# A change to a kernel

A Trainium2 kernel in raw Bass for eight cores. Each change is traced through the code before it is run; then its result is given, and at the end why.

## The inputs

From the reference program:

~~~python
kernel_name = 'mk_vit_tower_postln_d1_tok_img256_r4_b70ae5'
~~~

The reference program's inputs, by name, type and shape, before any split over the cores:

~~~text
x: float32 [128, 64, 64, 3]
L0_tok_fc0_w: float32 [3, 32]
L0_tok_fc0_b: float32 [32]
L0_tok_sw0: float32 [32, 32, 20, 20]
L0_tok_cw0: float32 [32, 32]
L0_tok_cb0: float32 [32]
L0_tok_sw1: float32 [32, 32, 20, 20]
L0_tok_cw1: float32 [32, 32]
L0_tok_cb1: float32 [32]
L0_tok_sw2: float32 [32, 32, 20, 20]
L0_tok_cw2: float32 [32, 32]
L0_tok_cb2: float32 [32]
L0_tok_sw3: float32 [32, 32, 20, 20]
L0_tok_cw3: float32 [32, 32]
L0_tok_cb3: float32 [32]
L0_tok_fc1_w: float32 [32, 64]
L0_tok_fc1_b: float32 [64]
L0_tok_fc2_w: float32 [64, 1]
L0_tok_fc2_b: float32 [1]
L0_attn_Wk: float32 [64, 64]
L0_attn_Wv: float32 [64, 64]
L0_attn_Wr: float32 [64, 64]
L0_attn_Wo: float32 [64, 64]
L0_attn_Wk_ffn: float32 [64, 256]
L0_attn_Wv_ffn: float32 [256, 64]
L0_attn_Wr_ffn: float32 [64, 64]
L0_attn_g1: float32 [64]
L0_attn_b1: float32 [64]
L0_attn_g2: float32 [64]
L0_attn_b2: float32 [64]
L0_attn_spatial_decay: float32 [64]
L0_attn_spatial_first: float32 [64]
L0_ffn_W1: float32 [64, 256]
L0_ffn_b1: float32 [256]
L0_ffn_Wg: float32 [256, 8]
L0_ffn_bg: float32 [8]
L0_ffn_Wd: float32 [8, 256, 64]
L0_ffn_bd: float32 [8, 64]
~~~

## The kernel

This version passes the check below. Parts that the changes do not touch are left out, as marked.

~~~python
from contextlib import ExitStack
import numpy as np
import concourse.bass as bass
from concourse import mybir
F32 = mybir.dt.float32
ALU = mybir.AluOpType
ACT = mybir.ActivationFunctionType
AX = mybir.AxisListType
B, HW, CH, MODES, LAYERS = 128, 64, 32, 20, 4
G = 16
CORES = B // G
PAIRS, QUADS = G // 2, G // 4
J = 4
OCTS = PAIRS // J
OCT = 2 * HW * HW
KR = 2 * MODES
HID, E = 256, 8
T64, CT = HW, HW
TOK, TILES = G * HW // 2, G * HW // 128
TAIL_W = (("ident", 128), ("wk", 128), ("wv", 128), ("wr", 128), ("wo", 128), ("wr_f", 128), ("wk_f", 2 * HID), ("w1", 2 * HID),
          ("wv_f", 2 * CT), ("wg", 2 * E), ("wd", 2 * E * CT), ("b1m", 2), ("bd", TOK), ("bg", TILES * E), ("rank", TILES * E),
          ("g1", 1), ("b1", 1), ("g2", 1), ("b2", 1), ("decay", 1), ("first", 1), ("eps", 1))
TAIL_WORDS = sum(words for name, words in TAIL_W)
NEG = -1e38
FC2_COLS = 15 + 32
FC = 128 + FC2_COLS
W_MODES = list(range(0, MODES, 2)) + list(range(1, MODES, 2))
def dft_tables():
# ... lines 29 to 36 left out
    for i in range(2):
        over_h[i, :, 0, 0], over_h[i, :, 0, 1] = cos, -sin
        over_h[i, :, 1, 0], over_h[i, :, 1, 1] = sin, cos
        rows = back_h[64 * i:64 * i + KR].reshape(4, 2, 5, 2, 2, 4, 8)
        c6, s6 = (a.T.reshape(4, 5, 4, 2, 8).transpose(0, 1, 3, 2, 4) for a in (cos, sin))
        rows[:, 0, :, :, 0], rows[:, 1, :, :, 0] = c6, -s6
        rows[:, 0, :, :, 1], rows[:, 1, :, :, 1] = s6, c6
        back_w[64 * i:64 * i + MODES, i], back_w[64 * i + 32:64 * i + 32 + MODES, i] = (twice * cos.T)[W_MODES], (-twice * sin.T)[W_MODES]
    for i in range(J):
        for odd in range(2):
            over_w[i, :, odd, 0, :, i // 2, i % 2], over_w[i, :, odd, 1, :, i // 2, i % 2] = cos[:32, odd::2], -sin[:32, odd::2]
    return {"t_over_w": over_w.reshape(128, J * KR), "t_over_h": over_h.reshape(128, 2 * KR),
# ... lines 49 to 51 left out
            "t_bias": np.concatenate([np.eye(128), np.tile(np.arange(128) % CH == 24, (128, 1))], axis=1)}
def build(nc, t, out):
    with ExitStack() as ctx:
        def sem(name):
            return ctx.enter_context(nc.semaphore(name))
        MODE_WORDS = CH // 2 * KR * G + 2 * 5 * MODES * CH
        fc0_w = ctx.enter_context(nc.sbuf_tensor("fc0_parts", [128, 256], F32))[:, :]
        WORDS = 53208 - 256 - MODE_WORDS
        arena = ctx.enter_context(nc.sbuf_tensor("arena", [128, WORDS], F32))
        with nc.sbuf_tensor("modes", [128, MODE_WORDS], F32) as modes:
            pass
        parts = ctx.enter_context(nc.sbuf_tensor("parts", [128, MODE_WORDS], F32))
        ps = ctx.enter_context(nc.psum_tensor("ps", [128, 8, 512], F32))
        top = [0]
        def take(n):
            top[0] += n
            assert top[0] <= WORDS, top
            return arena[:, top[0] - n:top[0]]
# ... lines 70 to 75 left out
        TW = 4096
        T = [take(TW), take(TW)]
        XT = take(4096)
        GEL = ([T[i // 4][:, 1024 * (i % 4):1024 * (i % 4) + 1024] for i in range(8)]
# ... lines 80 to 82 left out
        Z = arena[:, top[0] - 8192:top[0]]
        Y = modes[:, 0:CH // 2 * KR * G]
        VW = MODES * CH
        V = [T[0][:, VW * g:VW * g + VW] for g in range(5)] + [Y[:, 8192 + VW * g:8192 + VW * g + VW] for g in range(3)]
        ZS = [Y[:, 0:8192], Z]
        SW = 5 * 8 * CH
        stage = take(SW)
        SF = 5 * MODES * CH
        S = modes[:, MODE_WORDS - 2 * SF:MODE_WORDS - SF]
        W = [take(8 * 128) for a in range(5)] + [T[1][:, a * 1024:(a + 1) * 1024] for a in range(4)] + [T[0][:, 2560:3584]]
        W_ALL = arena[:, top[0] - 5 * 1024:top[0]]
# ... lines 94 to 97 left out
        XQ = MODE_WORDS - SF
# ... lines 99 to 103 left out
        SLOTS = 4
# ... lines 105 to 108 left out
        NCONST = 4
        consts, biases_loaded, quads_loaded, layer_w = (sem(n) for n in ("consts", "biases_loaded", "quads_loaded", "layer_w"))
        gated = sem("gated")
        xin_loaded = [sem(f"xin_loaded{i}") for i in range(SLOTS)]
        fc0_loaded, fc0_summed, fc0_negated, bias_sb, bias_ps, ones_loaded = (
            sem(n) for n in ("fc0_loaded", "fc0_summed", "fc0_negated", "bias_sb", "bias_ps", "ones_loaded"))
        xq_ready, fold0_ps, x0_ps, x0_dve, idle_ready = (sem(n) for n in ("xq_ready", "fold0_ps", "x0_ps", "x0_dve", "idle_ready"))
        x_ready = sem("x_ready")
        halves_sb, halves_dve, t_sb, y_ps, y_sb = (sem(n) for n in ("halves_sb", "halves_dve", "t_sb", "y_ps", "y_sb"))
        f2_ps, xt_sb = sem("f2_ps"), sem("xt_sb")
        staged, w_spread, a_spread = [sem(f"staged{i}") for i in range(3)], sem("w_spread"), sem("a_spread")
        mix_ps, s_sb = sem("mix_ps"), sem("s_sb")
        v_loaded, v_first = [sem(f"v_loaded{i}") for i in range(PAIRS)], sem("v_first")
        z_ps, z_dve, o_ps = sem("z_ps"), sem("z_dve"), sem("o_ps")
        fc_loaded = sem("fc_loaded")
        fc1_ps, g_sb, fc2_ps, ht_sb = (sem(n) for n in ("fc1_ps", "g_sb", "fc2_ps", "ht_sb"))
        tp_ps, c_ps = sem("tp_ps"), sem("c_ps")
        tail_loaded, stored, dve_step, var_in, std_in = (sem(n) for n in ("tail_loaded", "stored", "dve_step", "var_in", "std_in"))
        ln_in, hT_sb, kvr_ps, y_in, wo_ps = sem("ln_in"), sem("hT_sb"), sem("kvr_ps"), sem("y_in"), sem("wo_ps")
        kf_ps, r2_ps, relu_sb, kk_sb, vf_ps = sem("kf_ps"), sem("r2_ps"), sem("relu_sb"), sem("kk_sb"), sem("vf_ps")
        w1_ps, hid_sb, hid_lo_sb, wd_split, lg_ps = (sem(n) for n in ("w1_ps", "hid_sb", "hid_lo_sb", "wd_split", "lg_ps"))
        prod_sb, ex_ps, gates_in, gT_ps, gT_sb = sem("prod_sb"), sem("ex_ps"), sem("gates_in"), sem("gT_ps"), sem("gT_sb")
        bd_ps, bd_sb, v_in, sig_sb, scan_in = sem("bd_ps"), sem("bd_sb"), sem("v_in"), sem("sig_sb"), sem("scan_in")
        top_in, past_in, p_in, exp_sb, logits_in = sem("top_in"), sem("past_in"), sem("p_in"), sem("exp_sb"), sem("logits_in")
        centred, summed, prod_act, new_v_in = sem("centred"), sem("summed"), sem("prod_act"), sem("new_v_in")
        pool_y, x1_in, hx_in, out_ready = sem("pool_y"), sem("x1_in"), sem("hx_in"), sem("out_ready")
        block = ctx.enter_context(nc.Block())
        def bank(i):
            return ps[:, i, :]
        Y_RING, F2_PAIRS, S_RING, Z_PAIRS = (4, 5, 6, 7), (0, 2), (4, 5, 6, 7), (4, 6)
        OUT_PAIRS, LAST_PAIRS = (0, 2) * 6 + (4, 6, 0, 2), (0, 2) * 8
        UNITS = ((0, 0, 0), (0, 1, 0), (0, 2, 0), (0, 0, 1), (0, 3, 0), (0, 1, 1), (1, 0, 0), (0, 2, 1),
                 (1, 1, 0), (0, 3, 1), (1, 2, 0), (1, 0, 1), (1, 3, 0), (1, 1, 1), (1, 2, 1), (1, 3, 1))
        HID_RING, EX_RING, TP_BANKS = (0, 1, 2, 4), (3, 5, 6), ((0, 7), (6, 0), (6, 0))
        WARM_FIRST, WARM_SECOND = 3, 4
        WARM = (4, 0, 11, 3, 1, 4, 1, 1)
        FC_ORDER = tuple(range(0, 12, 2)) + tuple(range(1, 12, 2)) + tuple(range(12, 32))
        FC1_PAIRS, FC2_BANK = (4, 6) * 3 + (0, 2) + (4, 6, 2) * 8, 0
        def fc_block(n):
            return G * (n % 2) + n // 2
        def r(ap):
            return ap.bitcast(mybir.dt.float32r)
        def out_pair(l, n):
            return (LAST_PAIRS if l == LAYERS - 1 else OUT_PAIRS)[n]
        def bank8(i):
            return ps[:, i, :].rearrange("p (h w) -> p h w", h=8)
        def load_x(eng):
            for s in range(SLOTS):
                src = t["x"][s // 2, :, 2048 * (s % 2):2048 * (s % 2) + 2048].rearrange("p (q f) -> q p f", q=4)
                eng.dma_start(xq[:, 512 * s:512 * s + 512], src).then_inc(xin_loaded[s], 16)
        def x0_half(s, i, half):
            h0 = 32 * (s % 2) + 16 * half
            return x[:, s // 2 * OCT:(s // 2 + 1) * OCT].rearrange("p (h i w) -> p i h w", h=HW, i=2)[:, i, h0:h0 + 16, :]
        def x0_psum(g, half):
            b = X0_BANKS[g] + 2 * half
            return ps[:, b:b + 2, :].rearrange("p b (h w) -> p (b h) w", w=HW)
        def xcols(c, i):
            o, k = divmod(c, 8)
            return x[:, o * OCT:(o + 1) * OCT].rearrange("p (h i w) -> p i h w", h=HW, i=2)[:, i, 8 * k:8 * k + 8, :]
        ACT_SPREADS = {7: 4, 12: 6}
        POOL_SPREADS = {n: i + 1 for i, n in enumerate(n for n in range(15) if n not in ACT_SPREADS)}
        def x_rows(l, u, hh):
            last = max(n for n, (o, k, i) in enumerate(UNITS) if (o, i) == divmod(u, 2) and k // 2 == hh)
            return (l - 1) * 32 + 24 + 2 * (last + 1)
        FOLDS = [(u, hh) for u in range(2) for hh in range(2)] + [(u, hh) for hh in range(2) for u in (2, 3)]
        TURNS = (0, 1, 2, 3, 4, 6, 5, 7)
        DVE_FOLDS = (12, 13)
        def half_sums(eng, ops, l, q, done):
            e, odd = l * 16 + q, q % 2
            u, hh = FOLDS[q // 2]
            if q >= 6:
                eng.wait_ge(t_sb, l * 16 + 2 * TURNS.index((q - 6) // 2) + q % 2 + 1)
            else:
                eng.wait_ge(t_sb, l * 16)
            eng.wait_ge(x_ready, x_rows(l, u, hh))
            src = x[:, u // 2 * OCT:(u // 2 + 1) * OCT].rearrange(
                "p (h i v w) -> p i v h w", h=HW, i=2, v=2)[:, u % 2, :, 32 * hh:32 * hh + 32, :]
            ops.tensor_tensor(halves[e % 6].rearrange("p (h w) -> p h w", w=32), src[:, 0], src[:, 1],
                              ALU.subtract if odd else ALU.add).then_inc(done, 1)
        def spread(n, by_act=False):
            tt, a = divmod(n, 5)
            Q = 4 if tt < 2 else 2
# ... lines 191 to 200 left out
        def s_part(s, tt, a):
            return s[:, a * 640:a * 640 + 640].rearrange("p (o y) -> p o y", o=CH)[:, :, 8 * tt:min(8 * tt + 8, MODES)]
        def z_pair(n):
            return Z_PAIRS[n % 2]
        def z_turn(n):
            g, oh = divmod(n, 2)
            j0 = 4 * (g // 2 % 2) + g % 2
            dst = ZS[g // 4].rearrange("p (h j o e) -> p j o h e", h=16, j=8, e=2)
            return dst[:, j0:j0 + 3:2, 16 * oh:16 * oh + 16], ps[:, z_pair(n):z_pair(n) + 2, :]
        def load_v(eng, g, c0=0, c1=VW, loaded=None, sides=(0, 1)):
            for kk in sides:
                p0 = 4 * (g // 2) + 2 * kk + g % 2
                src = S[p0:p0 + 113:16, :].rearrange("p (a f) -> p a f", a=5)[:, :, c0:c1]
                eng.dma_start(V[g][64 * kk:64 * kk + KR, c0:c1], src).then_inc(loaded or v_loaded[g], 16)
        tail_w = W_ALL[:, 0:TAIL_WORDS]
        c0, cut = 0, {}
        for name, words in TAIL_W:
            cut[name] = tail_w[:, c0:c0 + words]
            c0 += words
        bufs = [x[:, TOK * i:TOK * i + TOK] for i in range(2 * G)]
        (dev, hT, decay_t, v_sb, r_sb, top_now, carry_e, new_e, past_e, now_e,
         past_p, now_v, den, x1, hx, r2_sb, vf_sb, moe, res) = bufs[:19]
        new_v = moe
        kk, hid = x[:, 19 * TOK:23 * TOK], x[:, 23 * TOK:27 * TOK]
        o_all, q_all, p_all = (x[:, 27 * TOK + (TOK + 8) * i:27 * TOK + (TOK + 8) * i + TOK + 1] for i in range(3))
        hid_hi, hid_lo, wd_hi, wd_lo = (parts[:, i:i + n] for i, n in ((0, 2048), (2048, 2048), (MODE_WORDS - SF, 1024), (MODE_WORDS - SF + 1024, 1024)))
        PROD, POOL_SUMS = (E + 1) * CT, TILES - 2
        ACT_PRODUCTS = (3, 6)
        prod = [Z[:, PROD * k:PROD * k + PROD] for k in range(TILES)]
        prod_all = Z[:, 0:PROD * TILES]
        stats = [Z[:, PROD * TILES + 64 * i:PROD * TILES + 64 * i + 64] for i in range(9)]
        bn, mv, rstd = stats[0][:, 0:6 * TILES], stats[1][:, 0:2 * TILES], stats[2][:, 0:TILES]
        lg, gate, pmax, psum_e = stats[3], stats[4], stats[5][:, 0:TILES], stats[6][:, 0:TILES]
        spare, exps = stats[7], stats[8]
        gT = Z[:, PROD * TILES + 640:PROD * TILES + 768]
        def starts(ap):
            return ap.rearrange("p (q t) -> p q t", t=T64)[:, :, 0:1]
        def by_row(ap):
            return ap.rearrange("p (m h) -> p h m", h=4)
        def by_tile(ap):
            return ap.rearrange("p (h m) -> p h m", h=4)
        def part(ap, h):
            return ap[:, 128 * h:128 * h + 128]
        def products(n):
            acts = len([m for m in ACT_PRODUCTS if m <= n])
            return (prod_act, acts) if n in ACT_PRODUCTS else (prod_sb, n + 1 - acts)
        def gated_tile(n):
            return 2 * (n % 4) + n // 4
        def tail_tensor(pe):
            mm = nc.tensor.matmul
            def keep_warm(n):
                for _ in range(n):
                    mm(bank(3), cut["ident"], cut["wd"][:, 0:TOK], start=True, stop=True)
            def turn(i, src):
                for h in range(4):
                    pe.wait_ge(ln_in, 2 * i + h // 2 + 1)
                    ins = nc.tensor.transpose(part(bank(TP_BANKS[i][h // 2]), h % 2), part(src, h), cut["ident"])
                    if h % 2:
                        ins.then_inc(tp_ps, 1)
            def hidden(w, filled):
                for i in range(2):
                    for m in range(2):
                        c = HID * i + 128 * m
                        mm(bank(HID_RING[2 * i + m]), cut[w][:, c:c + 128], hT, start=True, stop=True).then_inc(filled, 1)
            pe.wait_ge(tail_loaded, 16)
            keep_warm(WARM[0])
            turn(0, dev)
            keep_warm(WARM[1])
            pe.wait_ge(hT_sb, 2)
            for b, w in ((1, "wk"), (2, "wv"), (4, "wr")):
                mm(bank(b), cut[w], hT, start=True, stop=True).then_inc(kvr_ps, 1)
            keep_warm(WARM[2])
            pe.wait_ge(y_in, 1)
            for h in range(4):
                mm(part(bank(5), h), by_row(past_p)[:, h], cut["wo"], start=True, stop=True).then_inc(wo_ps, 1)
            keep_warm(WARM[3])
            turn(1, dev)
            keep_warm(WARM[4])
            pe.wait_ge(hT_sb, 4)
            hidden("wk_f", kf_ps)
            for h in range(4):
                mm(part(bank(7), h), part(hT, h), cut["wr_f"], start=True, stop=True).then_inc(r2_ps, 1)
            for i in range(2):
                pe.wait_ge(kk_sb, 2 * i + 2)
                for h in range(4):
                    for m in range(2):
                        c = 64 * (2 * h + i)
                        f = TOK * (2 * i + m)
                        ins = mm(bank(5)[:, c:c + 64], part(kk[:, f:f + TOK], h), cut["wv_f"][:, 64 * m:64 * m + 64],
                                 start=m == 0, stop=m == 1)
            ins.then_inc(vf_ps, 1)
            keep_warm(WARM[5])
            turn(2, dev)
            keep_warm(WARM[6])
            pe.wait_ge(hT_sb, 6)
            hidden("w1", w1_ps)
            keep_warm(WARM[7])
            for i in range(2):
                pe.wait_ge(hid_sb, 2 * i + 2)
                for h in range(4):
                    for m in range(2):
                        k, f = 2 * h + i, TOK * (2 * i + m)
                        ins = mm(bank(7)[:, E * k:E * k + E], part(hid[:, f:f + TOK], h), cut["wg"][:, E * m:E * m + E],
                                 start=m == 0, stop=m == 1)
            ins.then_inc(lg_ps, 1)
            pe.wait_ge(wd_split, 4)
            for n in range(TILES):
                i, h = divmod(n, 4)
                pe.wait_ge(hid_lo_sb, 2 * i + 2)
                if n >= 3:
                    pe.wait_ge(*products(n - 3))
                o = bank(EX_RING[n % 3])
                for m in range(2):
                    f, w = TOK * (2 * i + m), slice(TOK * m, TOK * m + TOK)
                    hi, lo = (r(part(a[:, f:f + TOK], h)) for a in (hid_hi, hid_lo))
                    mm(o, hi, r(wd_hi[:, w]), start=m == 0, stop=False)
                    mm(o, hi, r(wd_lo[:, w]), start=False, stop=False)
                    ins = mm(o, lo, r(wd_hi[:, w]), start=False, stop=m == 1)
                ins.then_inc(ex_ps, 1)
                if n == 1:
                    pe.wait_ge(gates_in, 1)
                    nc.tensor.transpose(bank(0)[0:64, 0:128], gate, cut["ident"]).then_inc(gT_ps, 1)
                    mm(bank(1), cut["ident"], dev, start=True, stop=False)
                    pe.wait_ge(gT_sb, 1)
                    mm(bank(1), gT[0:64, :], cut["bd"][0:64, :], start=False, stop=True).then_inc(bd_ps, 1)
        def tail_scalar(act):
            tables = [0]
            def table(f):
                nc.scalar.activation(spare[:, tables[0]:tables[0] + 1], cut["eps"], f)
                tables[0] += 1
            def norm(i):
                act.wait_ge(var_in, i + 1)
                nc.scalar.activation(rstd, mv.rearrange("p (k s) -> p k s", s=2)[:, :, 1], ACT.Sqrt,
                                     bias=cut["eps"]).then_inc(std_in, 1)
            def turned(i, dst, gain=1.0, bias=0.0):
                for k in range(2):
                    act.wait_ge(tp_ps, 2 * i + k + 1)
                    src = bank(TP_BANKS[i][k])[:, 0:256].rearrange("p (h m) -> p h m", h=2)
                    nc.scalar.activation(dst[:, 2 * k:2 * k + 2], src, ACT.Identity, scale=gain, bias=bias).then_inc(hT_sb, 1)
            act.wait_ge(tail_loaded, 16)
            table(ACT.Sqrt)
            norm(0)
            table(ACT.Exp)
            turned(0, by_row(hT), cut["g1"], cut["b1"])
            act.wait_ge(kvr_ps, 2)
            nc.scalar.activation(v_sb, bank(2), ACT.Identity).then_inc(v_in, 1)
            for i, ap in enumerate((carry_e, new_e, now_e)):
                act.wait_ge(scan_in, i + 1)
                nc.scalar.activation(ap, ap, ACT.Exp).then_inc(exp_sb, 1)
            act.wait_ge(past_in, 1)
            nc.scalar.activation(past_e, past_e, ACT.Exp).then_inc(exp_sb, 1)
# ... lines 352 to 355 left out
            table(ACT.Sigmoid)
            turned(1, by_tile(hT), cut["g2"], cut["b2"])
            for f in range(4):
                act.wait_ge(kf_ps, f + 1)
                nc.scalar.activation(kk[:, TOK * f:TOK * f + TOK], bank(HID_RING[f]), ACT.Relu).then_inc(relu_sb, 1)
            act.wait_ge(r2_ps, 4)
            nc.scalar.activation(r2_sb, bank(7), ACT.Sigmoid).then_inc(sig_sb, 1)
# ... lines 363 to 366 left out
            for f in range(4):
                act.wait_ge(w1_ps, f + 1)
                nc.scalar.activation(hid[:, TOK * f:TOK * f + TOK], bank(HID_RING[f]), ACT.Gelu,
                                     bias=cut["b1m"][:, f % 2:f % 2 + 1]).then_inc(hid_sb, 1)
            table(ACT.Exp)
            act.wait_ge(logits_in, 1)
            nc.scalar.activation(exps, lg, ACT.Exp).then_inc(exp_sb, 1)
            table(ACT.Sqrt)
            act.wait_ge(bd_ps, 1)
            nc.scalar.activation(prod_all.rearrange("p (k e c) -> p k e c", k=TILES, c=CT)[:, :, 0],
                                 bank(1).rearrange("p (k c) -> p k c", c=CT), ACT.Identity).then_inc(bd_sb, 1)
            for n in ACT_PRODUCTS:
                k = gated_tile(n)
                act.wait_ge(ex_ps, n + 1)
                act.wait_ge(gates_in, 1)
                for e in range(E):
                    ins = nc.scalar.mul(prod[k][:, CT * (e + 1):CT * (e + 2)], bank(EX_RING[n % 3])[:, CT * e:CT * e + CT],
                                        gate[:, E * k + e:E * k + e + 1])
                ins.then_inc(prod_act, 1)
            norm(3)
        def tail_gpsimd(pool):
            pool.wait_ge(tail_loaded, 16)
            pool.wait_ge(o_ps, LAYERS * 32)
            for m in range(2):
                w = slice(TOK * m, TOK * m + TOK)
                nc.gpsimd.tensor_tensor(r(wd_hi[:, w]), cut["wd"][:, w], zero.to_broadcast([128, TOK]),
                                        ALU.add).then_inc(wd_split, 1)
                pool.wait_ge(wd_split, 2 * m + 1)
                nc.gpsimd.tensor_tensor(r(wd_lo[:, w]), cut["wd"][:, w], wd_hi[:, w], ALU.subtract).then_inc(wd_split, 1)
            pool.wait_ge(v_in, 1)
            pool.wait_ge(exp_sb, 2)
# ... lines 398 to 405 left out
            pool.wait_ge(pool_y, 2)
            nc.gpsimd.tensor_tensor(past_p, past_p, now_v, ALU.add).then_inc(pool_y, 1)
            pool.wait_ge(pool_y, 3)
            pool.wait_ge(sig_sb, 1)
            nc.gpsimd.tensor_tensor(past_p, past_p, r_sb, ALU.mult).then_inc(pool_y, 1)
            pool.wait_ge(x1_in, 1)
            nc.gpsimd.tensor_tensor(hx, ht, x1, ALU.add).then_inc(hx_in, 1)
            for n in range(POOL_SUMS):
                k = gated_tile(n)
                pool.wait_ge(*products(n))
                lower, upper = (prod[k][:, c:c + E // 2 * CT] for c in (CT, CT + E // 2 * CT))
                nc.gpsimd.tensor_tensor(lower, lower, upper, ALU.add).then_inc(summed, 1)
        def tail_vector(dve):
            steps, norms = [0], [0]
            def step(ins):
                steps[0] += 1
                ins.then_inc(dve_step, 1)
                dve.wait_ge(dve_step, steps[0])
            tt, stt = nc.vector.tensor_tensor, nc.vector.scalar_tensor_tensor
            reduce = nc.vector.tensor_reduce
            def tile(ap, k):
                return ap[:, CT * k:CT * k + CT]
            def moments(src, k):
                return nc.vector.bn_stats(bn[:, 6 * k:6 * k + 6], tile(src, k))
            def aggregate(k):
                return nc.vector.bn_aggr(mv[:, 2 * k:2 * k + 2], bn[:, 6 * k:6 * k + 6])
            def tiles(ap):
                return ap.rearrange("p (k c) -> p k c", c=CT)
            def normalise(src, dst, done):
                norms[0] += 1
                dve.wait_ge(var_in, norms[0])
                means = mv.rearrange("p (k s) -> p k s", s=2)[:, :, 0:1]
                tt(tiles(dst), tiles(src), means.to_broadcast([128, TILES, CT]), ALU.subtract).then_inc(centred, 1)
                dve.wait_ge(std_in, norms[0])
                step(nc.vector.reciprocal(rstd, rstd))
                dve.wait_ge(centred, norms[0])
                for i in range(2):
                    half, k = dst[:, TOK // 2 * i:TOK // 2 * (i + 1)], slice(TILES // 2 * i, TILES // 2 * (i + 1))
                    scale = rstd[:, k].rearrange("p (k o) -> p k o", o=1).to_broadcast([128, TILES // 2, CT])
                    tt(tiles(half), tiles(half), scale, ALU.mult).then_inc(done, 1)
            def layer_norm(src, dst, done):
                for k in range(TILES):
                    ins = moments(src, k)
                step(ins)
                for k in range(TILES):
                    ins = aggregate(k)
                ins.then_inc(var_in, 1)
                normalise(src, dst, done)
            layer_norm(ht, dev, ln_in)
            dve.wait_ge(tail_loaded, 16)
            nc.vector.memset(o_all[:, 0:1], NEG)
            nc.vector.memset(q_all[:, 0:1], 0.0)
            nc.vector.memset(p_all[:, 0:1], 0.0)
            nc.vector.tensor_scalar(cut["first"], cut["first"], 1.0 / T64, None, ALU.mult)
            step(nc.vector.tensor_scalar(cut["decay"], cut["decay"], 1.0 / T64, None, ALU.mult))
            step(nc.vector.tensor_copy(decay_t, cut["decay"].to_broadcast([128, TOK])))
            step(nc.vector.memset(starts(decay_t), NEG))
            k_ps = bank(1)
            o_prev, o_now = o_all[:, 0:TOK], o_all[:, 1:TOK + 1]
            dve.wait_ge(kvr_ps, 1)
            step(nc.vector.tensor_tensor_scan(o_now, decay_t, k_ps, NEG, ALU.add, ALU.max))
            step(stt(carry_e, o_prev, cut["decay"], o_now, ALU.add, ALU.subtract))
            nc.vector.memset(starts(carry_e), NEG).then_inc(scan_in, 1)
            tt(new_e, k_ps, o_now, ALU.subtract).then_inc(scan_in, 1)
            dve.wait_ge(scan_in, 2)
            step(nc.vector.memset(starts(o_prev), NEG))
            stt(top_now, k_ps, cut["first"], o_prev, ALU.add, ALU.max).then_inc(top_in, 1)
            dve.wait_ge(top_in, 1)
            stt(now_e, k_ps, cut["first"], top_now, ALU.add, ALU.subtract).then_inc(scan_in, 1)
            dve.wait_ge(exp_sb, 2)
            step(nc.vector.tensor_tensor_scan(q_all[:, 1:TOK + 1], carry_e, new_e, 0.0, ALU.mult, ALU.add))
            nc.vector.memset(starts(q_all[:, 0:TOK]), 0.0)
            dve.wait_ge(new_v_in, 1)
            step(nc.vector.tensor_tensor_scan(p_all[:, 1:TOK + 1], carry_e, new_v, 0.0, ALU.mult, ALU.add))
            nc.vector.memset(starts(p_all[:, 0:TOK]), 0.0).then_inc(p_in, 1)
            dve.wait_ge(exp_sb, 4)
            step(tt(den, past_e, q_all[:, 0:TOK], ALU.mult))
            step(tt(den, den, now_e, ALU.add))
            step(nc.vector.reciprocal(den, den))
            dve.wait_ge(pool_y, 4)
            tt(past_p, past_p, den, ALU.mult).then_inc(y_in, 1)
            dve.wait_ge(wo_ps, 4)
            tt(x1, ht, bank(5), ALU.add).then_inc(x1_in, 1)
            dve.wait_ge(x1_in, 1)
            layer_norm(x1, dev, ln_in)
            for f in range(4):
                dve.wait_ge(relu_sb, f + 1)
                k = kk[:, TOK * f:TOK * f + TOK]
                tt(k, k, k, ALU.mult).then_inc(kk_sb, 1)
            dve.wait_ge(vf_ps, 1)
            dve.wait_ge(sig_sb, 2)
            step(tt(vf_sb, r2_sb, bank(5), ALU.mult))
            dve.wait_ge(hx_in, 1)
            step(tt(x1, hx, vf_sb, ALU.add))
            layer_norm(x1, dev, ln_in)
            for f in range(4):
                c = slice(TOK * f, TOK * f + TOK)
                dve.wait_ge(hid_sb, f + 1)
                step(nc.vector.tensor_copy(r(hid_hi[:, c]), hid[:, c]))
                tt(r(hid_lo[:, c]), hid[:, c], hid_hi[:, c], ALU.subtract).then_inc(hid_lo_sb, 1)
            def te(ap):
                return ap.rearrange("p (k e) -> p k e", e=E)
            def over_e(ap):
                return ap.rearrange("p (k o) -> p k o", o=1).to_broadcast([128, TILES, E])
            dve.wait_ge(lg_ps, 1)
            step(tt(lg, bank(7)[:, 0:E * TILES], cut["bg"], ALU.add))
            step(reduce(pmax, te(lg), AX.X, ALU.max))
            tt(te(lg), te(lg), over_e(pmax), ALU.subtract).then_inc(logits_in, 1)
            dve.wait_ge(logits_in, 1)
            step(stt(gate, lg, 0.0, cut["rank"], ALU.is_equal, ALU.mult))
            step(reduce(pmax, te(gate), AX.X, ALU.max))
            step(tt(te(gate), te(gate), over_e(pmax), ALU.is_equal))
            dve.wait_ge(exp_sb, 5)
            step(reduce(psum_e, te(exps), AX.X, ALU.add))
            step(nc.vector.reciprocal(psum_e, psum_e))
            tt(te(gate), te(gate), over_e(psum_e), ALU.mult).then_inc(gates_in, 1)
            dve.wait_ge(gates_in, 1)
            def product(n):
                k = gated_tile(n)
                dve.wait_ge(ex_ps, n + 1)
                tt(prod[k][:, CT:PROD].rearrange("p (e c) -> p e c", e=E), bank(EX_RING[n % 3]).rearrange("p (e c) -> p e c", e=E),
                   gate[:, E * k:E * k + E].rearrange("p (e o) -> p e o", o=1).to_broadcast([128, E, CT]),
                   ALU.mult).then_inc(prod_sb, 1)
            def expert_sum(n):
                k = gated_tile(n)
                dve.wait_ge(bd_sb, 1)
                if n < POOL_SUMS:
                    dve.wait_ge(summed, n + 1)
                else:
                    dve.wait_ge(*products(n))
                m = 1 + (E // 2 if n < POOL_SUMS else E)
                step(reduce(tile(moe, k), prod[k][:, 0:CT * m].rearrange("p (e c) -> p c e", e=m), AX.X, ALU.add))
                step(moments(moe, k))
                return aggregate(k)
            product(0)
            dve.wait_ge(gT_ps, 1)
            nc.vector.tensor_copy(gT[0:64, :], bank(0)[0:64, 0:128]).then_inc(gT_sb, 1)
            product(1)
            for n in range(2, TILES):
                if n not in ACT_PRODUCTS:
                    product(n)
                expert_sum(n - 2)
            expert_sum(TILES - 2)
            expert_sum(TILES - 1).then_inc(var_in, 1)
            normalise(moe, res, out_ready)
        @block.gpsimd
        def _(pool):
            pool.dma_start(quads, t["t_quads"]).then_inc(quads_loaded, 16)
            nc.gpsimd.memset(zero, 0.0).then_inc(gated, 1)
            pool.wait_ge(gated, 1)
            def fold(l, quarters):
                for q in quarters:
                    half_sums(pool, nc.gpsimd, l, q, halves_sb)
            pool.wait_ge(quads_loaded, 16)
            pool.wait_ge(staged[0], 16)
            for n in range(5):
                spread(n)
            for l in range(LAYERS):
                pool.wait_ge(staged[1], l * 16 + 16)
                pool.wait_ge(y_ps, l * 32 + 32)
                for n in (5, 6, 8, 9):
                    spread(n)
                pool.wait_ge(staged[2], l * 16 + 16)
                for n in (10, 11, 13, 14):
                    pool.wait_ge(mix_ps, l * 15 + n - 9)
                    spread(n)
                if l + 1 < LAYERS:
                    pool.wait_ge(staged[0], l * 16 + 32)
                    for n in range(5):
                        spread(n)
                    pool.wait_ge(v_first, 32 * (l + 1))
                    for g in range(PAIRS):
                        pool.wait_ge(v_loaded[g], 32 * (l + 1))
                    fold(l + 1, [q for q in range(16) if q not in DVE_FOLDS])
            tail_gpsimd(pool)
        @block.sync
        def _(sp):
            load_x(sp)
            for dst, name in ((over_w, "t_over_w"), (over_h, "t_over_h"),
                              (back_h, "t_back_h"), (back_w, "t_back_w")):
                sp.dma_start(dst, t[name]).then_inc(consts, 16)
            sp.dma_start(stage, t["sw"][0, 0:128]).then_inc(staged[0], 16)
            sp.wait_ge(w_spread, 5)
            sp.dma_start(stage, t["sw"][0, 128:256]).then_inc(staged[1], 16)
            for l in range(LAYERS):
                if l:
                    sp.wait_ge(x_ready, l * 32 + 24)
                sp.dma_start(cwb, t["cwb"][l]).then_inc(layer_w, 16)
                sp.wait_ge(w_spread, l * 13 + 9)
                sp.wait_ge(a_spread, l * 6 + 4)
                sp.dma_start(stage[0:64, :], t["sw"][l, 256:320]).then_inc(staged[2], 16)
                sp.wait_ge(s_sb, l * 15 + 15)
                load_v(sp, 0, 0, VW // 2, v_first, sides=(0,))
                load_v(sp, 0, VW // 2, VW, sides=(0,))
                load_v(sp, 1, sides=(0,))
                for g in range(2, PAIRS):
                    load_v(sp, g)
                sp.wait_ge(w_spread, l * 13 + 13)
                if l + 1 < LAYERS:
                    sp.wait_ge(a_spread, l * 6 + 6)
                    sp.dma_start(stage, t["sw"][l + 1, 0:128]).then_inc(staged[0], 16)
                    sp.wait_ge(w_spread, l * 13 + 18)
                    sp.dma_start(stage, t["sw"][l + 1, 128:256]).then_inc(staged[1], 16)
            sp.wait_ge(mix_ps, LAYERS * 15)
            sp.dma_start(tail_w, t["tail_w"]).then_inc(tail_loaded, 16)
            sp.wait_ge(v_first, 32 * LAYERS)
            for g in range(PAIRS):
                sp.wait_ge(v_loaded[g], 32 * LAYERS)
            sp.dma_start(fc_raw, t["fc_w"]).then_inc(fc_loaded, 16)
            for i in range(2):
                sp.dma_start(fc2_w[1][64 * i:64 * i + 64, :], t["fc_w"][64 - 64 * i:128 - 64 * i, 128:FC]).then_inc(fc_loaded, 16)
            for i in range(2):
                c = slice(TOK // 2 * i, TOK // 2 * (i + 1))
                sp.wait_ge(out_ready, i + 1)
                sp.dma_start(out[:, c], res[:, c]).then_inc(stored, 16)
            sp.wait_ge(stored, 32)
        @block.tensor
        def _(pe):
            mm = nc.tensor.matmul
            pe.wait_ge(idle_ready, 1)
            for n in range(WARM_FIRST):
                mm(bank(1), idle[:, 0:128], idle, start=True, stop=True)
            pe.wait_ge(bias_sb, 1)
            for i in range(2):
                m = mm(bank(2)[:, 128 * i:128 * i + 128], bias_t[:, 128:256], bias_rows, start=True, stop=True)
            m.then_inc(bias_ps, 1)
            for n in range(WARM_SECOND):
                mm(bank(1), idle[:, 0:128], idle, start=True, stop=True)
            pe.wait_ge(fc0_negated, 1)
            def fold0(g):
                s, i = FOLD0[g]
                pe.wait_ge(xq_ready, s + 1)
                for odd in range(2):
                    for v in range(2):
                        for q in range(4):
                            rows = slice(32 * q, 32 * q + 32)
                            o = bank(FOLD0_BANKS[g] + q)[:, 256 * odd:256 * odd + 256].rearrange("p (h w) -> p h w", w=32)
                            w = (fc0_n if odd and v else fc0_w)[rows, 128 * i:128 * i + 128]
                            src = xq[rows, 512 * s:512 * s + 512].rearrange("p (h v w) -> p v h w", v=2, w=32)[:, v]
                            m = mm(o, w, src, start=v == 0, stop=v == 1)
                m.then_inc(fold0_ps, 1)
            def x0(g):
                s, i = X0_ORDER[g]
                for q in range(4):
                    rows = slice(32 * q, 32 * q + 32)
                    m = mm(bank(X0_BANKS[g] + q), fc0_w[rows, 128 * i:128 * i + 128], xq[rows, 512 * s:512 * s + 512],
                           start=True, stop=True)
                m.then_inc(x0_ps, 1)
            def fc1(k):
# ... lines 655 to 660 left out
                for j in range(4):
                    for e in (2 * k, 2 * k + 1):
                        rows, a, c0 = slice(32 * j, 32 * j + 32), (j + e) % 2, 512 * fc_block(FC_ORDER[e])
                        ins = mm(bank(FC1_PAIRS[e] + j // 2)[64 * a:64 * a + 64, :], fc1_w[rows, 64 * (j % 2):64 * (j % 2) + 64],
                                 x[rows, c0:c0 + 512], start=True, stop=True)
                ins.then_inc(fc1_ps, 1)
            def fc2(b):
                pe.wait_ge(g_sb, max(FC_ORDER.index(2 * b), FC_ORDER.index(2 * b + 1)) + 1)
                for half in range(2):
                    for v in (2 * b, 2 * b + 1):
                        e, q = FC_ORDER.index(v), 2 * half + v % 2
                        ins = mm(bank(FC2_BANK)[32 * q:32 * q + 32, :], fc2_w[e % 2][:, 15 - b:47 - b],
                                 gel[e][:, 512 * half:512 * half + 512], start=b == 0, stop=b == G - 1)
                ins.then_inc(fc2_ps, 1)
            fold0(0)
            fold0(1)
# ... lines 677 to 679 left out
            for l in range(LAYERS):
                pe.wait_ge(consts, 16 * NCONST)
                for u in range(4):
# ... lines 683 to 690 left out
                    for k in range(8):
# ... lines 692 to 696 left out
                        for c in range(2):
                            o = bank(Y_RING[n % 4])[:, 160 * c:160 * c + 160].rearrange("p (x v m) -> p x v m", x=2, v=2)
                            for odd in range(2):
                                for p in range(0, 128, 64):
                                    c0 = odd * 2048 + (2 * k + c) * 128
                                    m = mm(o[p:p + 64, :, odd], T[u % 2][:, c0 + p // 64:c0 + 128:2], over_w[:, 80 * odd:80 * odd + 80],
                                           start=True, stop=True)
                        m.then_inc(y_ps, 1)
                for n in range(6):
# ... lines 706 to 716 left out
                    for out_ri in range(2):
                        for ri in range(2):
                            for q in range(4 if tt < 2 else 2):
                                for e in range(2):
                                    rows, t0, c0 = slice(64 * e, 64 * e + 64), MODES * (2 * ri + out_ri), (MODES * ri + 8 * tt + 2 * q + k2) * 256
                                    m = mm(bank(F2_PAIRS[n % 2] + e)[32 * q:32 * q + MODES, 256 * out_ri:256 * out_ri + 256],
                                           over_h[rows, t0:t0 + MODES], Y[rows, c0:c0 + 256], start=ri == 0, stop=ri == 1)
                    m.then_inc(f2_ps, 1)
                for n in range(15):
                    tt, a = divmod(n, 5)
                    P = 128 if tt < 2 else 64
# ... lines 728 to 757 left out
                def channels(m):
# ... lines 759 to 762 left out
                    for g in range(2):
                        for n in (2 * m, 2 * m + 1):
                            o, k, i = UNITS[n]
                            for a in range(2):
                                rows, cols = (slice(64 * b, 64 * b + 64) for b in (a, a ^ i))
                                ins = mm(bank8(out_pair(l, n) + g)[cols], cw[rows, rows],
                                         xcols(8 * o + 2 * k + g, i)[rows], start=True, stop=False)
                    ins.then_inc(c_ps, 1)
                def finish(n):
                    o, k, i = UNITS[n]
                    pe.wait_ge(z_dve, l * 16 + 8 * o + 4 * i + 4)
                    pe.wait_ge(c_ps, l * 8 + n // 2 + 1)
                    for h in range(8):
                        for a in range(2):
                            z0 = (4 * k + h // 2) * 512 + (4 * i + 2 * a) * 64 + h % 2
                            for g in range(2):
                                q, cols = slice(64 * g, 64 * g + 64), slice(64 * a, 64 * a + 64)
                                m = mm(bank(out_pair(l, n) + g)[cols, 64 * h:64 * h + 64],
                                       ZS[o][q, z0:z0 + 127:2], back_w[q, q], start=False, stop=h == 7)
                    m.then_inc(o_ps, 2)
# ... lines 783 to 829 left out
            def x0(g, half):
                act.wait_ge(x0_ps, g + 1)
                nc.scalar.activation(x0_half(*X0_ORDER[g], half), x0_psum(g, half), ACT.Identity).then_inc(x_ready, 2)
# ... lines 833 to 860 left out
                def fc_gelu(e):
                    act.wait_ge(fc1_ps, e // 2 + 1)
                    if e >= 18:
                        act.wait_ge(fc2_ps, FC_ORDER[e - 10] // 2 + 1)
                    pair = ps[:, FC1_PAIRS[e]:FC1_PAIRS[e] + 2, :].rearrange("p b f -> p (b f)")
                    nc.scalar.activation(gel[e], pair, ACT.Gelu, bias=fc1_b).then_inc(g_sb, 1)
# ... lines 867 to 881 left out
        def _(dve):
# ... lines 883 to 886 left out
            dve.wait_ge(bias_ps, 1)
            nc.vector.tensor_tensor(fc0_w, fc0_raw, bank(2)[:, 0:256], ALU.add).then_inc(fc0_summed, 1)
            dve.wait_ge(fc0_summed, 1)
            nc.vector.tensor_scalar(fc0_n, fc0_w, -1.0, None, ALU.mult).then_inc(fc0_negated, 1)
            def turn0(g):
                s, i = FOLD0[g]
                dve.wait_ge(fold0_ps, g + 1)
                for odd in range(2):
                    src = ps[:, FOLD0_BANKS[g]:FOLD0_BANKS[g] + 4, 256 * odd:256 * odd + 256]
                    dst = T[i][:, 2048 * odd:2048 * odd + 2048].rearrange(
                        "p (c h e) -> p h c e", h=HW, e=2)[:, 32 * (s % 2):32 * (s % 2) + 32]
                    nc.vector.transpose(dst, src).then_inc(t_sb, 1)
            def turn(l, u, quarter):
                hh, odd = divmod(quarter, 2)
                q = 2 * FOLDS.index((u, hh)) + odd
                e = l * 16 + q
                if q in DVE_FOLDS:
                    dve.wait_ge(halves_dve, (l - 1) * 2 + q - 11)
                else:
                    dve.wait_ge(halves_sb, (l - 1) * 14 + (q if q < 12 else q - 2) + 1)
                src = halves[e % 6].rearrange("p (h w) -> p h w", w=32)
                dst = T[u % 2][:, 2048 * odd:2048 * odd + 2048].rearrange(
                    "p (c h e) -> p h c e", h=HW, e=2)[:, 32 * hh:32 * hh + 32]
                nc.vector.transpose(dst, src).then_inc(t_sb, 1)
# ... lines 911 to 914 left out
            for l in range(LAYERS):
# ... lines 916 to 925 left out
                for n in range(6):
                    M = 128 if n < 4 else 64
# ... lines 928 to 953 left out
            dve.wait_ge(fc2_ps, G)
            nc.vector.tensor_scalar(ht, bank(FC2_BANK), fc2_b, None, ALU.add).then_inc(ht_sb, 1)
            dve.wait_ge(ht_sb, 1)
            tail_vector(dve)
def twice(a):
    n = a.shape[1]
    d = np.zeros((128, 2 * n), a.dtype)
    d[:64, :n], d[64:, n:] = a, a
    return d
def tail_weights(a):
    A, F = "L0_attn_", "L0_ffn_"
    halves = lambda w: w.reshape(2, 128, -1).transpose(1, 0, 2).reshape(128, -1)
    column = lambda v: np.tile(v, 2).reshape(128, 1)
# ... lines 967 to 969 left out
    w = {"ident": np.eye(128, dtype=np.float32), "wk": twice(a[A + "Wk"]), "wv": twice(a[A + "Wv"]), "wr": twice(a[A + "Wr"]),
# ... lines 971 to 973 left out
         "bg": np.tile(a[F + "bg"], (128, TILES)),
         "rank": np.tile(np.arange(E, 0, -1).astype(np.float32), (128, TILES)),
# ... lines 976 to 979 left out
def laid_out(inputs):
# ... lines 981 to 985 left out
    F = a["x"].dtype
# ... lines 987 to 1002 left out
    d["fc_b"] = np.stack([np.tile(a["L0_tok_fc0_b"], 4), np.tile(a["L0_tok_fc1_b"], 2),
# ... lines 1004 to 1009 left out
def kernel(**inputs):
    import concourse.bacc as bacc
    from concourse.bass_utils import run_bass_kernel_spmd
    nc = bacc.Bacc("TRN2", target_bir_lowering=False, num_devices=1)
    in_maps = laid_out(inputs)
    t = {k: nc.dram_tensor(k, v.shape, F32, kind="ExternalInput").ap() for k, v in in_maps[0].items()}
    out = nc.dram_tensor("out", (128, TOK), F32, kind="ExternalOutput").ap()
    build(nc, t, out)
    r = run_bass_kernel_spmd(nc, in_maps, core_ids=list(range(CORES)))
    h = np.stack([r.results[c]["out"] for c in range(CORES)])
    return h.reshape(CORES, 2, OCTS, 2, 16, 4, 2, CT).transpose(0, 2, 1, 3, 6, 4, 5, 7).reshape(B, HW, CT)
~~~

## The check

Each version is built for the chip and then run in the instruction-level simulator with its race detector on. The run must end, and the outputs must be finite and agree with the reference within bounds. A version can fail by a data race, a semaphore race, a deadlock, NaN or inf, wrong values, a read of memory that it has not written, or a refusal by the build. The simulator fills memory that was never written with NaN and refuses most reads of bytes that still belong to an earlier tile. The race detector takes semaphore waits and drains, with what follows from them, as order. Queue order serves between TensorE's matmuls and transposes, except in the row-tile case below; on another engine it does not order a compute instruction's write after an earlier compute instruction's read, whatever the distance. It also counts as data races, when nothing orders them, two engines on one PSUM bank and 32-partition quadrant, reads included; two matmuls from different row tiles of one tiling mode into one bank and quadrant; and two Pool instructions in which different Q7 cores both read or both write the same 16 partitions, the cores being counted from each operand's start partition. A wait on an engine's compute instruction covers its earlier compute instructions. Most reads of SBUF or PSUM bytes last written under another tensor's name are refused, padding included.

## Change 1, to the kernel above

~~~diff
--- before.py
+++ after.py
@@ -131,6 +131,7 @@
         bd_ps, bd_sb, v_in, sig_sb, scan_in = sem("bd_ps"), sem("bd_sb"), sem("v_in"), sem("sig_sb"), sem("scan_in")
         top_in, past_in, p_in, exp_sb, logits_in = sem("top_in"), sem("past_in"), sem("p_in"), sem("exp_sb"), sem("logits_in")
         centred, summed, prod_act, new_v_in = sem("centred"), sem("summed"), sem("prod_act"), sem("new_v_in")
+        lgT_ps, lgT_sb, moe_in, bn_in = sem("lgT_ps"), sem("lgT_sb"), sem("moe_in"), sem("bn_in")
         pool_y, x1_in, hx_in, out_ready = sem("pool_y"), sem("x1_in"), sem("hx_in"), sem("out_ready")
         block = ctx.enter_context(nc.Block())
         def bank(i):
@@ -141,7 +142,7 @@
                  (1, 1, 0), (0, 3, 1), (1, 2, 0), (1, 0, 1), (1, 3, 0), (1, 1, 1), (1, 2, 1), (1, 3, 1))
         HID_RING, EX_RING, TP_BANKS = (0, 1, 2, 4), (3, 5, 6), ((0, 7), (6, 0), (6, 0))
         WARM_FIRST, WARM_SECOND = 3, 4
-        WARM = (4, 0, 11, 3, 1, 4, 1, 1)
+        WARM = (4, 0, 11, 3, 1, 4, 1)
         FC_ORDER = tuple(range(0, 12, 2)) + tuple(range(1, 12, 2)) + tuple(range(12, 32))
         FC1_PAIRS, FC2_BANK = (4, 6) * 3 + (0, 2) + (4, 6, 2) * 8, 0
         def fc_block(n):
@@ -232,7 +233,7 @@
         bn, mv, rstd = stats[0][:, 0:6 * TILES], stats[1][:, 0:2 * TILES], stats[2][:, 0:TILES]
         lg, gate, pmax, psum_e = stats[3], stats[4], stats[5][:, 0:TILES], stats[6][:, 0:TILES]
         spare, exps = stats[7], stats[8]
-        gT = Z[:, PROD * TILES + 640:PROD * TILES + 768]
+        gT, lgT = (Z[:, PROD * TILES + a:PROD * TILES + b] for a, b in ((640, 768), (768, 1024)))
         def starts(ap):
             return ap.rearrange("p (q t) -> p q t", t=T64)[:, :, 0:1]
         def by_row(ap):
@@ -294,14 +295,24 @@
             keep_warm(WARM[6])
             pe.wait_ge(hT_sb, 6)
             hidden("w1", w1_ps)
-            keep_warm(WARM[7])
+            def logits(i):
+                for m in range(2):
+                    f = TOK * (2 * i + m)
+                    for h in range(4):
+                        ins = mm(bank(7)[32 * h:32 * h + E, 128 * i:128 * i + 128], cut["wg"][:, E * m:E * m + E],
+                                 part(hid[:, f:f + TOK], h), start=m == 0, stop=m == 1)
+                ins.then_inc(lgT_ps, 1)
+            pe.wait_ge(hid_sb, 2)
+            logits(0)
+            mm(bank(1), cut["ident"], dev, start=True, stop=False)
+            pe.wait_ge(hid_sb, 4)
+            logits(1)
             for i in range(2):
-                pe.wait_ge(hid_sb, 2 * i + 2)
+                pe.wait_ge(lgT_sb, i + 1)
                 for h in range(4):
-                    for m in range(2):
-                        k, f = 2 * h + i, TOK * (2 * i + m)
-                        ins = mm(bank(7)[:, E * k:E * k + E], part(hid[:, f:f + TOK], h), cut["wg"][:, E * m:E * m + E],
-                                 start=m == 0, stop=m == 1)
+                    k, rows = 2 * h + i, slice(32 * h, 32 * h + E)
+                    ins = mm(bank(0)[:, E * k:E * k + E], lgT[rows, 128 * i:128 * i + 128], cut["ident"][rows, rows],
+                             start=True, stop=True)
             ins.then_inc(lg_ps, 1)
             pe.wait_ge(wd_split, 4)
             for n in range(TILES):
@@ -320,7 +331,7 @@
                 if n == 1:
                     pe.wait_ge(gates_in, 1)
                     nc.tensor.transpose(bank(0)[0:64, 0:128], gate, cut["ident"]).then_inc(gT_ps, 1)
-                    mm(bank(1), cut["ident"], dev, start=True, stop=False)
+                if n == 2:
                     pe.wait_ge(gT_sb, 1)
                     mm(bank(1), gT[0:64, :], cut["bd"][0:64, :], start=False, stop=True).then_inc(bd_ps, 1)
         def tail_scalar(act):
@@ -498,17 +509,23 @@
             dve.wait_ge(hx_in, 1)
             step(tt(x1, hx, vf_sb, ALU.add))
             layer_norm(x1, dev, ln_in)
+            def logits_out(i):
+                c = slice(128 * i, 128 * i + 128)
+                dve.wait_ge(lgT_ps, i + 1)
+                nc.vector.tensor_copy(lgT[:, c], bank(7)[:, c]).then_inc(lgT_sb, 1)
             for f in range(4):
                 c = slice(TOK * f, TOK * f + TOK)
                 dve.wait_ge(hid_sb, f + 1)
                 step(nc.vector.tensor_copy(r(hid_hi[:, c]), hid[:, c]))
                 tt(r(hid_lo[:, c]), hid[:, c], hid_hi[:, c], ALU.subtract).then_inc(hid_lo_sb, 1)
+                if f in (1, 2):
+                    logits_out(f - 1)
             def te(ap):
                 return ap.rearrange("p (k e) -> p k e", e=E)
             def over_e(ap):
                 return ap.rearrange("p (k o) -> p k o", o=1).to_broadcast([128, TILES, E])
             dve.wait_ge(lg_ps, 1)
-            step(tt(lg, bank(7)[:, 0:E * TILES], cut["bg"], ALU.add))
+            step(tt(lg, bank(0)[:, 0:E * TILES], cut["bg"], ALU.add))
             step(reduce(pmax, te(lg), AX.X, ALU.max))
             tt(te(lg), te(lg), over_e(pmax), ALU.subtract).then_inc(logits_in, 1)
             dve.wait_ge(logits_in, 1)
@@ -534,9 +551,13 @@
                 else:
                     dve.wait_ge(*products(n))
                 m = 1 + (E // 2 if n < POOL_SUMS else E)
-                step(reduce(tile(moe, k), prod[k][:, 0:CT * m].rearrange("p (e c) -> p c e", e=m), AX.X, ALU.add))
-                step(moments(moe, k))
-                return aggregate(k)
+                reduce(tile(moe, k), prod[k][:, 0:CT * m].rearrange("p (e c) -> p c e", e=m), AX.X, ALU.add).then_inc(moe_in, 1)
+            def expert_moments(n):
+                dve.wait_ge(moe_in, n + 1)
+                moments(moe, gated_tile(n)).then_inc(bn_in, 1)
+            def expert_aggregate(n):
+                dve.wait_ge(bn_in, n + 1)
+                return aggregate(gated_tile(n))
             product(0)
             dve.wait_ge(gT_ps, 1)
             nc.vector.tensor_copy(gT[0:64, :], bank(0)[0:64, 0:128]).then_inc(gT_sb, 1)
@@ -545,8 +566,17 @@
                 if n not in ACT_PRODUCTS:
                     product(n)
                 expert_sum(n - 2)
-            expert_sum(TILES - 2)
-            expert_sum(TILES - 1).then_inc(var_in, 1)
+                if n > 2:
+                    expert_moments(n - 3)
+                if n > 3:
+                    expert_aggregate(n - 4)
+            for n in range(TILES, TILES + 2):
+                expert_sum(n - 2)
+                expert_moments(n - 3)
+                expert_aggregate(n - 4)
+            expert_moments(TILES - 1)
+            expert_aggregate(TILES - 2)
+            expert_aggregate(TILES - 1).then_inc(var_in, 1)
             normalise(moe, res, out_ready)
         @block.gpsimd
         def _(pool):
~~~

### Trace

1. The hunks, in order.
 - Four semaphores are added: `lgT_ps, lgT_sb, moe_in, bn_in`.
 - `WARM` loses its last entry, and `keep_warm(WARM[7])` goes with it.
 - `lgT` is 256 new words in `Z`, after `gT`.
 - TensorE: `logits(i)` writes transposed logits into bank 7 at partitions 32h to 32h+7. The `ident`×`dev` matmul to bank 1 moves up. A second loop multiplies `lgT[rows]` by an 8×8 identity into bank 0. The closing `bd` matmul moves from n == 1 to n == 2.
 - VectorE: `logits_out` copies bank 7 to `lgT` after f = 1 and f = 2. `lg` is now read from bank 0.
 - The expert sum is split into sum, moments and aggregate, which are spread over later trips.

2. Space and names. `PROD` = 9·64 = 576 and `PROD * TILES` = 4608. `lgT` covers words 5376 to 5631 of `Z`, which has 8192. `stats` ends at 4608 + 576 = 5184 and `gT` covers 5248 to 5375, so nothing overlaps. `WARM` now has indices 0 to 6, and the last printed use is `WARM[6]`.

3. Accumulation in `logits(i)`. For i = 0, the four m = 0 matmuls start groups at partitions 0, 32, 64 and 96, columns 0 to 127. The four m = 1 matmuls then add. The Trainium skill's PSUM page says `first_mm` clears bits per bank and 32-partition quadrant, so the four groups do not disturb each other. For i = 1, start=True clears the bits of bank 7 but not the data in columns 0 to 127, so those finished sums survive. Operands are `wg` [128, 8] and `hid` [128, 128], both from all 128 rows, and the output is [8, 128]. That is legal.

4. Does the copy read unwritten PSUM? `bank(7)[:, c]` covers all 128 partitions, while the new matmuls write 8 per quadrant. The other partitions were filled earlier by `mm(part(bank(7), h), part(hT, h), cut["wr_f"], ...)`, which writes [128, 128] for each h, under the same tensor `ps`. The bytes are finite and are not used afterwards. The sigmoid that reads bank 7 precedes the Gelus on ScalarE, so `pe.wait_ge(hid_sb, 2)` covers it before `logits(0)`.

5. Is bank 7 ever touched by two engines at once?
 - TensorE: `pe.wait_ge(hid_sb, 2)`, `logits(0)` raising `lgT_ps` to 1, the bank 1 matmul, `pe.wait_ge(hid_sb, 4)`, then `logits(1)`, which writes bank 7 in all four quadrants.
 - VectorE: at f = 1, `logits_out(0)` waits for `lgT_ps` ≥ 1 and reads `bank(7)[:, 0:128]`, raising `lgT_sb` to 1.
 - The only guard before `logits(1)` is `hid_sb` ≥ 4. It is raised by ScalarE's Gelus, whose waits are `w1_ps` f + 1, and these come from TensorE's `hidden`. Nothing there waits for VectorE's copy.
 - `pe.wait_ge(lgT_sb, 1)` comes only after `logits(1)`.
 So the read of columns 0 to 127 and the write of columns 128 to 255 are unordered. The columns are disjoint, but bank and quadrants are the same, which the check counts as a data race. In time, VectorE does a copy and a subtract of 512 columns for each f, so its f = 1 part may well finish near or after the fourth Gelu.

6. The second TensorE loop, for i = 0:
 - h = 0: `lgT[0:8, 0:128]` and `ident[0:8, 0:8]`, output `bank(0)[:, 0:8]`, all 128 partitions.
 - h = 1: rows 32 to 39, k = 2, output columns 16 to 23 of bank 0, again all partitions.
 - h = 2: rows 64 to 71, columns 32 to 39. h = 3: rows 96 to 103, columns 48 to 55.
 With i = 1 the same rows give k = 1, 3, 5, 7, and the last output is columns 56 to 63. The contraction is 8 rows starting at 0, 32, 64 or 96, so these are four different row tiles with a 128-column output.

7. Is queue order enough among those eight? The Trainium skill's PSUM page says that two writes from different row tiles of one tiling mode into one bank and quadrant collide even at separate columns, and software has to synchronise them. There is no wait between h = 0 and h = 1; the only waits are at the top of each i. The unchanged `x0` shows the layout that avoids this: `bank(X0_BANKS[g] + q)` gives each row tile its own bank. Here h = 0 and h = 1 meet in bank 0, quadrants 0 to 3, on every schedule. That is the second fault, of the same class as step 5. The values themselves are right: `lgT.T @ I` gives [128, 8] at `E * k`, matching the old order k = 2h + i.

8. Other accesses to banks 0 and 1. Bank 0 was last read by Gelu f = 0, covered by `hid_sb` ≥ 2. The gate transpose into bank 0 waits for `gates_in`, which follows the read of `lg`. The early bank 1 matmul comes after `hid_sb` ≥ 2, which covers Gelu f = 1. It also needs `dev`, which is complete because the third `turn` waited for `ln_in`. No other start=True reaches bank 1 before the `bd` matmul.

9. Moving `bd` to n = 2. TensorE raises `ex_ps` to 3, then waits for `gT_sb`. VectorE raises that after `product(0)` and `gT_ps` ≥ 1, which n = 1 provides. `bd_ps` then feeds `bd_sb`, and n = 3 on TensorE waits for `products(0)`, which does not depend on `bd`. No cycle forms. In the logits part, VectorE's f = 1 waits for `lgT_ps` 1, which needs only `hid_sb` 2, and f = 2 waits for 2, which needs `hid_sb` 4. ScalarE reaches that on its own.

10. The split sums. Sums run 0 to 5 inside the loop, then 6 and 7. Moments run 0 to 4, then 5, 6 and 7. Aggregates run 0 to 3, then 4, 5, 6 and 7. Each moments(n) waits for `moe_in` n + 1 and each aggregate(n) for `bn_in` n + 1, with single increments from one engine. The last, `expert_aggregate(TILES - 1)`, waits for `bn_in` = 8, and `var_in` covers the earlier ones. This part holds.

11. Weighing. The left-out `tail_scalar` lines lie before the Gelus or elsewhere, and no ScalarE wait there could order VectorE's later copy of `logits(0)`: that copy needs `hid_sb` 2, and both printed Gelus f = 2 and 3 wait for `w1_ps` alone. The bank 7 pair is met first in program order but depends on the absence of ordering. The four row tiles writing bank 0 with no wait between them are certain on every schedule. Both are PSUM bank conflicts, and no deadlock or wrong operand comes ahead of them. The forecast is a data race.

Verdict before the run: it fails with a data race (chance of passing: 3 in 100).

### Result

The version failed with a data race.

~~~text
PsumBankConflict: PSUM bank conflict (core 0): PE WRITE(ps) and the earlier DVE READ(ps) both use PSUM bank 7, partitions 0-31, and nothing orders them: the earlier instruction is DVE instruction #345 and engine PE is only synchronized with DVE instructions through #340.
Prior Instruction I-7544 : DVE TensorCopy wait:S[lgT_ps]>=1 out=[dt.float32@arena_set+26484:[[36312, 128], [1, 128]]] in=[dt.float32@ps_set+3584:[[4096, 128], [1, 128]]]  update:S[lgT_sb]++1
Current Instruction I-6167 :  PE Matmult wait:S[hid_sb]>=4 out=[dt.float32@ps_set+3712:[[4096, 8], [1, 128]]] in=[dt.float32@arena_set+13428:[[36312, 128], [1, 128]], dt.float32@arena_set+32500:[[36312, 128], [1, 8]]] start_tensor_calc=True stop_tensor_calc=False tile_size=(128, 32) tile_position=(0, 0) 
~~~

## Trying a fix

Step 5 found this: I-7544 is `logits_out(0)` reading bank 7, and I-6167 is the first matmul of `logits(1)`, held only by `hid_sb` ≥ 4. PE knows DVE through #340, not #345. A wait for `lgT_sb` ≥ 1 is missing. Step 7's row tiles in bank 0 need mending too.

~~~diff
--- before.py
+++ after.py
@@ -307,11 +307,11 @@
             mm(bank(1), cut["ident"], dev, start=True, stop=False)
             pe.wait_ge(hid_sb, 4)
+            pe.wait_ge(lgT_sb, 1)
             logits(1)
             for i in range(2):
                 pe.wait_ge(lgT_sb, i + 1)
-                for h in range(4):
-                    k, rows = 2 * h + i, slice(32 * h, 32 * h + E)
-                    ins = mm(bank(0)[:, E * k:E * k + E], lgT[rows, 128 * i:128 * i + 128], cut["ident"][rows, rows],
-                             start=True, stop=True)
+                o = bank(0)[:, 0:E * TILES].rearrange("p (h i e) -> p h i e", i=2, e=E)[:, :, i]
+                pick = cut["ident"].rearrange("p (h c) -> p h c", c=32)[:, :, 0:E]
+                ins = mm(o, lgT[:, 128 * i:128 * i + 128], pick, start=True, stop=True)
             ins.then_inc(lg_ps, 1)
             pe.wait_ge(wd_split, 4)
~~~

The wait puts the bank 7 copy before `logits(1)`; the copy needs only `lgT_ps` 1, so no cycle forms. Each half now uses one matmul over all 128 rows, so no row tiles meet in bank 0. Column 8(2h + i) + e receives row 32h + e. The other `lgT` rows hold finite `wr_f` results times zero. The remaining risks are the strided operands and a hidden fault in the split sums or left-out lines. Chance of passing: 88 in 100.

The patched version passed the check.

The run confirms that both edits together are clean; no run tested the one-matmul hunk alone, and the patched version was not run on a chip. The patch cures the fault. It gives up the overlap of `logits(1)` with the first copy; a separate bank for `logits(1)` could keep it.

## Why change 1 failed

The rule that decides is in the check and on the Trainium skill's PSUM page: two engines must be kept apart by bank and 32-partition quadrant, whatever the columns. Before the change, VectorE read bank 7 only after `lg_ps`, which TensorE raised on the last matmul of both halves, so no logits write was left to meet that read.

A chip would be harmed too whenever the two accesses overlap: the PSUM page reports a collision error and wrong data for the reader (not run here).

The trace in hindsight. The forecast was right. Step 5 decided it, and it holds. Its remark on timing was a guess, and the fault does not rest on it. Step 11's reading of the left-out `tail_scalar` lines is borne out: both gaps stand before the Gelu loop, and the message finds no order. Step 7's second fault, four row tiles writing bank 0 without a wait, was not reported by any run, so it stays likely, resting on the stated check and the PSUM page. The patched version does not have it: each half is one matmul over all 128 rows.

To carry over. When a PSUM result is produced in two parts so that VectorE can evacuate the first while TensorE writes the second, check that the parts lie in different banks or different 32-partition quadrants, or that a wait on the first copy precedes the second write; disjoint columns do not separate them.
